# Reordering of the hand-over from cross attention to the gated FFN's attention on PE and Pool, and the first pair's weight and bias refresh

A Trainium2 kernel in raw Bass, reviewed for correctness before it was run.

## The reference

~~~python
import numpy as np
import jax
import jax.numpy as jnp
def _softmax(x, axis=-1):
    return jax.nn.softmax(x, axis=axis)
def _gelu(x):
    return jax.nn.gelu(x, approximate=True)
def _silu(x):
    return jax.nn.silu(x)
def _sigmoid(x):
    return jax.nn.sigmoid(x)
def _layernorm(x, axis=-1, eps=1e-05):
    m = jnp.mean(x, axis=axis, keepdims=True)
    v = jnp.var(x, axis=axis, keepdims=True)
    return (x - m) / jnp.sqrt(v + eps)
def _scatter_add(tgt, idx, src, axis=0):
    return tgt.at[idx].add(src)
def _segment_sum(src, seg, n):
    return jax.ops.segment_sum(src, seg, n)
kernel_name = 'mk_flamingo_gated_d1_seqx_r8_f0e491'
def setup_inputs(seed: int=0):
    np.random.seed(seed)
    _w = jnp.asarray
    def _rec_inputs():
        import jax
        import jax.numpy as jnp
        _rk = jax.random.key(seed)
        x = 7.22e-05 + 1 * jax.random.normal(jax.random.fold_in(_rk, 1), (4, 256, 256), jnp.float32)
        _lenS = 256 - jax.random.randint(jax.random.fold_in(_rk, 7), (4,), 0, max(1, 256 // 4) + 1, jnp.int32)
        _lenS2 = 256 - jax.random.randint(jax.random.fold_in(_rk, 8), (4,), 0, max(1, 256 // 4) + 1, jnp.int32)
        _ctx_512P = jax.random.normal(jax.random.fold_in(_rk, 11), (4, 16, 64), jnp.float32)
        _ctx_512c = jax.random.dirichlet(jax.random.fold_in(_rk, 511), 0.3 * jnp.ones((16,), jnp.float32), (4, 256))
        _ctx_512t = jnp.einsum('bsk,bkd->bsd', _ctx_512c, _ctx_512P)
        _ctx_512t = _ctx_512t * jax.lax.rsqrt(jnp.mean(jnp.square(_ctx_512t)) + 1e-12) * 0.953939
        ctx_512 = -0.000514642 + 1.00011 * (_ctx_512t + 0.3 * jax.random.normal(jax.random.fold_in(_rk, 611), (4, 256, 64), jnp.float32))
        _g = jax.random.normal(jax.random.fold_in(_rk, 9001), (2, 1), jnp.float32)
        _g = jnp.sign(_g) * jnp.maximum(jnp.abs(_g), 1.0) + (_g == 0) * 1.0
        g_xattn = _g[0]
        g_ffn = _g[1]
        return (x, ctx_512, g_xattn, g_ffn)
    x, ctx_512, g_xattn, g_ffn = _rec_inputs()
    def _L0_xattn_setup():
        import jax, jax.numpy as jnp
        import numpy as np
        N_HEADS = 16
        N_KV_HEADS = 4
        ROPE_THETA = 10000.0
        EPS = 1e-05
        def _rms_norm(x, w):
            var = jnp.mean(x * x, axis=-1, keepdims=True)
            return x * jax.lax.rsqrt(var + EPS) * w
        def _rope_sin_cos(T, head_dim, dtype):
            inv_freq = 1.0 / ROPE_THETA ** (jnp.arange(0, head_dim, 2, dtype=jnp.float32) / head_dim)
            t = jnp.arange(T, dtype=jnp.float32)
            freqs = jnp.outer(t, inv_freq)
            emb = jnp.concatenate([freqs, freqs], -1)
            return (jnp.sin(emb).astype(dtype)[None, None], jnp.cos(emb).astype(dtype)[None, None])
        def _rotate_half(x):
            h = x.shape[-1] // 2
            x1, x2 = (x[..., :h], x[..., h:])
            return jnp.concatenate([-x2, x1], axis=-1)
        key = jax.random.key(seed)
        ks = jax.random.split(key, 6)
        B, T, C = (2, 256, 256)
        Ckv = C // N_HEADS * N_KV_HEADS
        return {'q': jax.random.normal(ks[0], (B, T, C), jnp.float32), 'k': jax.random.normal(ks[1], (B, T, Ckv), jnp.float32), 'v': jax.random.normal(ks[2], (B, T, Ckv), jnp.float32), 'q_norm_w': jnp.ones((C,), jnp.float32), 'k_norm_w': jnp.ones((Ckv,), jnp.float32), 'w_out': jax.random.normal(ks[3], (C, C), jnp.float32) * C ** (-0.5)}
    _L0_xattn_all = _L0_xattn_setup()
    _L0_xattn_in = {k: v for k, v in _L0_xattn_all.items() if k in ('q_norm_w', 'k_norm_w', 'w_out')}
    del _L0_xattn_all
    def _L0_ffn_setup():
        import jax, jax.numpy as jnp
        import numpy as np
        import math
        B, S, D = (2, 256, 256)
        H, HD = (16, 128)
        E, I = (4, 256)
        TOP_K = 2
        ROPE_THETA = 10000.0
        def _layernorm(x, w, b):
            mu = jnp.mean(x, axis=-1, keepdims=True)
            var = jnp.mean(jnp.square(x - mu), axis=-1, keepdims=True)
            return (x - mu) * jax.lax.rsqrt(var + 1e-05) * w + b
        def _rotate_half(x):
            x1, x2 = jnp.split(x, 2, axis=-1)
            return jnp.concatenate((-x2, x1), axis=-1)
        def _attention(h, wq, bq, wk, bk, wv, bv, wo, bo):
            b, s, _ = h.shape
            q = (h @ wq + bq).reshape(b, s, H, HD).transpose(0, 2, 1, 3)
            k = (h @ wk + bk).reshape(b, s, H, HD).transpose(0, 2, 1, 3)
            v = (h @ wv + bv).reshape(b, s, H, HD).transpose(0, 2, 1, 3)
            inv_freq = 1.0 / ROPE_THETA ** (jnp.arange(0, HD, 2, dtype=jnp.float32) / HD)
            freqs = jnp.arange(s, dtype=jnp.float32)[:, None] * inv_freq[None, :]
            emb = jnp.concatenate((freqs, freqs), axis=-1)
            cos = jnp.cos(emb)[None, None]
            sin = jnp.sin(emb)[None, None]
            q = q * cos + _rotate_half(q) * sin
            k = k * cos + _rotate_half(k) * sin
            scores = jnp.einsum('bhqd,bhkd->bhqk', q, k) / math.sqrt(HD)
            causal = jnp.tril(jnp.ones((s, s), bool))
            scores = jnp.where(causal[None, None], scores, jnp.finfo(jnp.float32).min)
            probs = jax.nn.softmax(scores.astype(jnp.float32), axis=-1).astype(q.dtype)
            out = jnp.einsum('bhqk,bhkd->bhqd', probs, v)
            out = out.transpose(0, 2, 1, 3).reshape(b, s, H * HD)
            return out @ wo + bo
        def _moe(h, w_gate, we1, be1, we2, be2):
            b, s, d = h.shape
            x = h.reshape(-1, d)
            t = x.shape[0]
            raw = jax.nn.softmax(x @ w_gate, axis=-1)
            top_vals, top_idx = jax.lax.top_k(raw, TOP_K)
            w = jax.nn.softmax(top_vals, axis=-1)
            comb = jnp.zeros((t, E), x.dtype).at[jnp.arange(t)[:, None], top_idx].add(w)
            hmid = jax.nn.gelu(jnp.einsum('td,edi->tei', x, we1) + be1[None], approximate=False)
            eout = jnp.einsum('tei,eid->ted', hmid, we2) + be2[None]
            out = jnp.einsum('te,ted->td', comb, eout)
            return out.reshape(b, s, d)
        key = jax.random.key(seed)
        ks = jax.random.split(key, 20)
        s = 0.02
        p = {'hidden_states': jax.random.normal(ks[0], (B, S, D), jnp.float32), 'wq': jax.random.normal(ks[1], (D, H * HD), jnp.float32) * s, 'bq': jnp.zeros((H * HD,), jnp.float32), 'wk': jax.random.normal(ks[2], (D, H * HD), jnp.float32) * s, 'bk': jnp.zeros((H * HD,), jnp.float32), 'wv': jax.random.normal(ks[3], (D, H * HD), jnp.float32) * s, 'bv': jnp.zeros((H * HD,), jnp.float32), 'wo': jax.random.normal(ks[4], (H * HD, D), jnp.float32) * s, 'bo': jnp.zeros((D,), jnp.float32), 'ln1_w': jnp.ones((D,), jnp.float32), 'ln1_b': jnp.zeros((D,), jnp.float32), 'ln2_w': jnp.ones((D,), jnp.float32), 'ln2_b': jnp.zeros((D,), jnp.float32), 'w_gate': jax.random.normal(ks[5], (D, E), jnp.float32) * s, 'we1': jax.random.normal(ks[6], (E, D, I), jnp.float32) * s, 'be1': jnp.zeros((E, I), jnp.float32), 'we2': jax.random.normal(ks[7], (E, I, D), jnp.float32) * s, 'be2': jnp.zeros((E, D), jnp.float32)}
        return p
    _L0_ffn_all = _L0_ffn_setup()
    _L0_ffn_in = {k: v for k, v in _L0_ffn_all.items() if k in ('wq', 'bq', 'wk', 'bk', 'wv', 'bv', 'wo', 'bo', 'ln1_w', 'ln1_b', 'ln2_w', 'ln2_b', 'w_gate', 'we1', 'be1', 'we2', 'be2')}
    del _L0_ffn_all
    return {'x': x, 'ctx_512': ctx_512, 'g_xattn': g_xattn, 'g_ffn': g_ffn, 'L0_xattn_q_norm_w': _L0_xattn_in['q_norm_w'], 'L0_xattn_k_norm_w': _L0_xattn_in['k_norm_w'], 'L0_xattn_w_out': _L0_xattn_in['w_out'], 'L0_ffn_wq': _L0_ffn_in['wq'], 'L0_ffn_bq': _L0_ffn_in['bq'], 'L0_ffn_wk': _L0_ffn_in['wk'], 'L0_ffn_bk': _L0_ffn_in['bk'], 'L0_ffn_wv': _L0_ffn_in['wv'], 'L0_ffn_bv': _L0_ffn_in['bv'], 'L0_ffn_wo': _L0_ffn_in['wo'], 'L0_ffn_bo': _L0_ffn_in['bo'], 'L0_ffn_ln1_w': _L0_ffn_in['ln1_w'], 'L0_ffn_ln1_b': _L0_ffn_in['ln1_b'], 'L0_ffn_ln2_w': _L0_ffn_in['ln2_w'], 'L0_ffn_ln2_b': _L0_ffn_in['ln2_b'], 'L0_ffn_w_gate': _L0_ffn_in['w_gate'], 'L0_ffn_we1': _L0_ffn_in['we1'], 'L0_ffn_be1': _L0_ffn_in['be1'], 'L0_ffn_we2': _L0_ffn_in['we2'], 'L0_ffn_be2': _L0_ffn_in['be2']}
def reference(x, ctx_512, g_xattn, g_ffn, L0_xattn_q_norm_w, L0_xattn_k_norm_w, L0_xattn_w_out, L0_ffn_wq, L0_ffn_bq, L0_ffn_wk, L0_ffn_bk, L0_ffn_wv, L0_ffn_bv, L0_ffn_wo, L0_ffn_bo, L0_ffn_ln1_w, L0_ffn_ln1_b, L0_ffn_ln2_w, L0_ffn_ln2_b, L0_ffn_w_gate, L0_ffn_we1, L0_ffn_be1, L0_ffn_we2, L0_ffn_be2):
    import jax
    import jax.numpy as jnp
    def _L0_xattn_ref(q, k, v, q_norm_w, k_norm_w, w_out):
        import jax, jax.numpy as jnp
        import numpy as np
        N_HEADS = 16
        N_KV_HEADS = 4
        ROPE_THETA = 10000.0
        EPS = 1e-05
        def _rms_norm(x, w):
            var = jnp.mean(x * x, axis=-1, keepdims=True)
            return x * jax.lax.rsqrt(var + EPS) * w
        def _rope_sin_cos(T, head_dim, dtype):
            inv_freq = 1.0 / ROPE_THETA ** (jnp.arange(0, head_dim, 2, dtype=jnp.float32) / head_dim)
            t = jnp.arange(T, dtype=jnp.float32)
            freqs = jnp.outer(t, inv_freq)
            emb = jnp.concatenate([freqs, freqs], -1)
            return (jnp.sin(emb).astype(dtype)[None, None], jnp.cos(emb).astype(dtype)[None, None])
        def _rotate_half(x):
            h = x.shape[-1] // 2
            x1, x2 = (x[..., :h], x[..., h:])
            return jnp.concatenate([-x2, x1], axis=-1)
        B, T, C = q.shape
        hd = C // N_HEADS
        g = N_HEADS // N_KV_HEADS
        q = _rms_norm(q, q_norm_w)
        k = _rms_norm(k, k_norm_w)
        q = q.reshape(B, T, N_HEADS, hd).transpose(0, 2, 1, 3)
        k = k.reshape(B, T, N_KV_HEADS, hd).transpose(0, 2, 1, 3)
        v = v.reshape(B, T, N_KV_HEADS, hd).transpose(0, 2, 1, 3)
        sin, cos = _rope_sin_cos(T, hd, q.dtype)
        q = q * cos + _rotate_half(q) * sin
        k = k * cos + _rotate_half(k) * sin
        qg = q.reshape(B, N_KV_HEADS, g, T, hd)
        scale = 1.0 / jnp.sqrt(jnp.asarray(hd, q.dtype))
        scores = jnp.einsum('bgnqd,bgkd->bgnqk', qg, k) * scale
        causal = jnp.tril(jnp.ones((T, T), bool))
        scores = jnp.where(causal, scores, jnp.asarray(-1e+30, scores.dtype))
        attn = jax.nn.softmax(scores, axis=-1)
        out = jnp.einsum('bgnqk,bgkd->bgnqd', attn, v)
        out = out.reshape(B, N_HEADS, T, hd).transpose(0, 2, 1, 3).reshape(B, T, C)
        return out @ w_out.T
    def _L0_ffn_ref(hidden_states, wq, bq, wk, bk, wv, bv, wo, bo, ln1_w, ln1_b, ln2_w, ln2_b, w_gate, we1, be1, we2, be2):
        import jax, jax.numpy as jnp
        import numpy as np
        import math
        B, S, D = (2, 256, 256)
        H, HD = (16, 128)
        E, I = (4, 256)
        TOP_K = 2
        ROPE_THETA = 10000.0
        def _layernorm(x, w, b):
            mu = jnp.mean(x, axis=-1, keepdims=True)
            var = jnp.mean(jnp.square(x - mu), axis=-1, keepdims=True)
            return (x - mu) * jax.lax.rsqrt(var + 1e-05) * w + b
        def _rotate_half(x):
            x1, x2 = jnp.split(x, 2, axis=-1)
            return jnp.concatenate((-x2, x1), axis=-1)
        def _attention(h, wq, bq, wk, bk, wv, bv, wo, bo):
            b, s, _ = h.shape
            q = (h @ wq + bq).reshape(b, s, H, HD).transpose(0, 2, 1, 3)
            k = (h @ wk + bk).reshape(b, s, H, HD).transpose(0, 2, 1, 3)
            v = (h @ wv + bv).reshape(b, s, H, HD).transpose(0, 2, 1, 3)
            inv_freq = 1.0 / ROPE_THETA ** (jnp.arange(0, HD, 2, dtype=jnp.float32) / HD)
            freqs = jnp.arange(s, dtype=jnp.float32)[:, None] * inv_freq[None, :]
            emb = jnp.concatenate((freqs, freqs), axis=-1)
            cos = jnp.cos(emb)[None, None]
            sin = jnp.sin(emb)[None, None]
            q = q * cos + _rotate_half(q) * sin
            k = k * cos + _rotate_half(k) * sin
            scores = jnp.einsum('bhqd,bhkd->bhqk', q, k) / math.sqrt(HD)
            causal = jnp.tril(jnp.ones((s, s), bool))
            scores = jnp.where(causal[None, None], scores, jnp.finfo(jnp.float32).min)
            probs = jax.nn.softmax(scores.astype(jnp.float32), axis=-1).astype(q.dtype)
            out = jnp.einsum('bhqk,bhkd->bhqd', probs, v)
            out = out.transpose(0, 2, 1, 3).reshape(b, s, H * HD)
            return out @ wo + bo
        def _moe(h, w_gate, we1, be1, we2, be2):
            b, s, d = h.shape
            x = h.reshape(-1, d)
            t = x.shape[0]
            raw = jax.nn.softmax(x @ w_gate, axis=-1)
            top_vals, top_idx = jax.lax.top_k(raw, TOP_K)
            w = jax.nn.softmax(top_vals, axis=-1)
            comb = jnp.zeros((t, E), x.dtype).at[jnp.arange(t)[:, None], top_idx].add(w)
            hmid = jax.nn.gelu(jnp.einsum('td,edi->tei', x, we1) + be1[None], approximate=False)
            eout = jnp.einsum('tei,eid->ted', hmid, we2) + be2[None]
            out = jnp.einsum('te,ted->td', comb, eout)
            return out.reshape(b, s, d)
        a = _attention(_layernorm(hidden_states, ln1_w, ln1_b), wq, bq, wk, bk, wv, bv, wo, bo)
        h = hidden_states + a
        m = _moe(_layernorm(h, ln2_w, ln2_b), w_gate, we1, be1, we2, be2)
        return h + m
    x = x + jnp.tanh(g_xattn[0]) * _L0_xattn_ref(_layernorm(x, axis=-1), ctx_512, ctx_512, L0_xattn_q_norm_w, L0_xattn_k_norm_w, L0_xattn_w_out)
    x = x + jnp.tanh(g_ffn[0]) * _L0_ffn_ref(_layernorm(x, axis=-1), L0_ffn_wq, L0_ffn_bq, L0_ffn_wk, L0_ffn_bk, L0_ffn_wv, L0_ffn_bv, L0_ffn_wo, L0_ffn_bo, L0_ffn_ln1_w, L0_ffn_ln1_b, L0_ffn_ln2_w, L0_ffn_ln2_b, L0_ffn_w_gate, L0_ffn_we1, L0_ffn_be1, L0_ffn_we2, L0_ffn_be2)
    return x
_drawn_inputs = setup_inputs
def setup_inputs(seed=0):
    import zlib
    import numpy as np
    out = dict(_drawn_inputs(seed))
    spreads = {'L0_xattn_q_norm_w': (1.0, 0.2),
     'L0_xattn_k_norm_w': (1.0, 0.2),
     'L0_ffn_bq': (0.0, 0.469),
     'L0_ffn_bk': (0.0, 0.602),
     'L0_ffn_bv': (0.0, 0.1),
     'L0_ffn_bo': (0.0, 0.1),
     'L0_ffn_ln1_w': (1.0, 0.2),
     'L0_ffn_ln1_b': (0.0, 0.1),
     'L0_ffn_ln2_w': (1.0, 0.2),
     'L0_ffn_ln2_b': (0.0, 0.1),
     'L0_ffn_be1': (0.0, 0.1),
     'L0_ffn_be2': (0.0, 0.1)}
    factors = {}
    for name, (base, spread) in spreads.items():
        noise = np.random.default_rng([zlib.crc32(name.encode()), seed]).standard_normal(out[name].shape)
        drawn = base * np.exp(spread * noise) if base else spread * noise
        out[name] = jnp.asarray(drawn.astype(out[name].dtype))
    for name, factor in factors.items():
        out[name] = (out[name] * factor).astype(out[name].dtype)
    return out
~~~

## The kernel before

This version deadlocked:

~~~text
DeadlockException: Deadlock detected!
simulate(): machine quiescent with 20 timeline(s) still parked — deadlock:
  core 0 I-1542: parked on SemWait { wait: SyncWait { sync_type: semaphore, id: 145, ant_name: Some("hT_half"), wait_mode: sem_ge_imm, wait_value: Some(1), wait_reg: None }, receive_overhead_ns: 8 }
  core 0 I-1544: parked on DeviceAcquire { device: Engine { engine: Activation, component: WAIT_STAGE }, role: OTHER, parts: DeviceParts { mask: 65535, mode: 0 } }
  core 0 I-1546: parked on DeviceAcquire { device: Engine { engine: Activation, component: WAIT_STAGE }, role: OTHER, parts: DeviceParts { mask: 65535, mode: 0 } }
  core 0 I-1548: parked on DeviceAcquire { device: Engine { engine: Activation, component: WAIT_STAGE }, role: OTHER, parts: DeviceParts { mask: 65535, mode: 0 } }
  core 0 I-2670: parked on SemWait { wait: SyncWait { sync_type: semaphore, id: 131, ant_name: Some("m7_pe"), wait_mode: sem_ge_imm, wait_value: Some(12), wait_reg: None }, receive_overhead_ns: 11 }
  core 0 I-4755: parked on DeviceAcquire { device: Engine { engine: PE, component: WAIT_STAGE }, role: OTHER, parts: DeviceParts { mask: 65535, mode: 0 } }
  core 0 I-4755: parked on SemWait { wait: SyncWait { sync_type: semaphore, id: 169, ant_name: Some("rope_done"), wait_mode: sem_ge_imm, wait_value: Some(2), wait_reg: None }, receive_overhead_ns: 29 }
[cut]
~~~

Parts that the change does not touch are left out, as marked.

~~~python
from contextlib import ExitStack
import numpy as np
import concourse.bass as bass
from concourse import mybir
F32 = mybir.dt.float32
F32R = mybir.dt.float32r
BF16 = mybir.dt.bfloat16
I32 = mybir.dt.int32
U16 = mybir.dt.uint16
ALU = mybir.AluOpType
ACT = mybir.ActivationFunctionType
AX = mybir.AxisListType
P = 128
B, S, D = 4, 256, 256
NT = B * S // P
KT = D // P
XH, XG, XD = 16, 4, 16
XS = 8
XP = 12
VP = 32
TLAG, VLAG = 3, 5
H, HD = 16, 128
NP = H // 2
U = 2 * B
NU = NP * U
LEAD = 6
E, I, IT = 4, 256, 2
NE = E * IT
WE_CUT = (KT * E * I + NE * D) // NP
BIG = 1e30
EPS = 1e-5
RSQRT_SEED = 1597463007.0
C_ID, C_MASK, C_XCOS, C_XSIN, C_RCOSQ, C_RSINQ, C_RCOSK, C_RSINK, C_TIE = 0, 128, 384, 416, 448, 704, 960, 1216, 1472
C_END = 1488
B_BQ, B_BK, B_L1W, B_L1B, B_L2W, B_L2B, B_BE1, B_END = 0, 16, 32, 34, 36, 38, 40, 48
R_QW, R_KW, R_BO, R_GX, R_GF, R_END = 0, 256, 320, 576, 577, 578
W_Q, W_K, W_V = 0, 1, 2
def build_kernel(nc, x, ctx_in, cst, cols, rows, bv, wqkv, wo, w_out_t, w_gate, be2, we, out):
    with ExitStack() as stack:
        def sb(name, shape, dt=F32):
            return stack.enter_context(nc.sbuf_tensor(name, shape, dt))
        def ps(name, shape=(P, 512), dt=F32):
            return stack.enter_context(nc.psum_tensor(name, list(shape), dt))
        def sem(name):
            return stack.enter_context(nc.semaphore(name))
# ... lines 46 to 77 left out
        QT = room[:, 0:4 * NT * P].rearrange("p (c n) -> p c n", c=4)
        V = sb("V", [P, NT, 256])
# ... lines 80 to 83 left out
        PR = probs[:, 0:2, :]
# ... lines 85 to 97 left out
        G = sb("G", [P, 2, 512])
        GH = o_parts[:, :, :].rearrange("p m (k n) -> p m k n", k=IT)
        GL = qk_parts[:, :, :].rearrange("p m (k n) -> p m k n", k=IT)
# ... lines 101 to 109 left out
        WC = sb("WC", [P, 2, 2, P])
        WS = sb("WS", [P, 2, 2, P])
# ... lines 112 to 116 left out
        WKC = sb("WKC", [P, 2, 64])
        WKS = sb("WKS", [P, 2, 64])
# ... lines 119 to 124 left out
        S_B = bank[0:2]
        PT_B = bank[2:4]
        O_B = bank[4:6]
# ... lines 128 to 156 left out
        NPX = XP * B
# ... lines 158 to 175 left out
        def chunk_at(j):
            return (j + LEAD) % 4, (j + LEAD) // 4 % 2
        def v_event(i, j):
            return j % 2 == 1 and (not isinstance(i, int) or (i < NP and 2 < B * i + (j + 3) // 2 < B * NP))
# ... lines 180 to 194 left out
        def _(sp):
# ... lines 196 to 213 left out
            def swap(n, q):
                sp.wait_ge(s["chunk_sin"], n + 1)
                sp.dma_start(qk_sw[q][0:64, :], qk_t[q][64:128, :]).then_inc(s[f"d_sw{q}"], 16)
                sp.dma_start(qk_sw[q][64:128, :], qk_t[q][0:64, :]).then_inc(s[f"d_sw{q}"], 16)
            for n in range(LEAD):
                swap(n, n % 4)
            def step(i, j):
                if unit(i, j, -LEAD):
                    swap(U * i + j + LEAD, (j + LEAD) % 4)
                if unit(i, j, 1):
                    sp.wait_ge(s["b_split"], U * i + j)
# ... lines 225 to 236 left out
        def _(pool):
# ... lines 238 to 245 left out
            pool.wait_ge(s["d_rows"], 16)
            pool.wait_ge(s["d_cst"], 16)
            for t in range(2):
                def table(col, heads):
                    return cst_sb[:, col + t * XD:col + (t + 1) * XD].unsqueeze(1).to_broadcast([P, heads, XD])
                w = rows_sb[:, R_KW:R_KW + 64].rearrange("p (h d) -> p h d", d=XD)
                c, sn = table(C_XCOS, 4), table(C_XSIN, 4)
                wks = WKS[:, t, :].rearrange("p (h d) -> p h d", d=XD)
                pool.tensor_tensor(WKC[:, t, :].rearrange("p (h d) -> p h d", d=XD), w, c, ALU.mult).then_inc(s["wtab_ready"], 1)
                pool.tensor_tensor(wks[:, :, 0:8], w[:, :, 8:16], sn[:, :, 0:8], ALU.mult).then_inc(s["wtab_ready"], 1)
                pool.tensor_tensor(wks[:, :, 8:16], w[:, :, 0:8], sn[:, :, 8:16], ALU.mult).then_inc(s["wtab_ready"], 1)
            for X in range(2):
                for t in range(2):
                    c = cst_sb[:, C_XCOS + t * XD:C_XCOS + (t + 1) * XD].unsqueeze(1).to_broadcast([P, 8, XD])
                    sn = cst_sb[:, C_XSIN + t * XD:C_XSIN + (t + 1) * XD].unsqueeze(1).to_broadcast([P, 8, XD])
                    w = rows_sb[:, R_QW + X * P:R_QW + (X + 1) * P].rearrange("p (h d) -> p h d", d=XD)
                    ws = WS[:, X, t, :].rearrange("p (h d) -> p h d", d=XD)
                    pool.tensor_tensor(WC[:, X, t, :].rearrange("p (h d) -> p h d", d=XD), w, c, ALU.mult)
                    pool.tensor_tensor(ws[:, :, 0:8], w[:, :, 8:16], sn[:, :, 0:8], ALU.mult)
                    last = pool.tensor_tensor(ws[:, :, 8:16], w[:, :, 0:8], sn[:, :, 8:16], ALU.mult)
            link(last)
            def prep(b, X):
                if X == 0:
                    pool.wait_ge(s["qn_ready"], b + 1)
                if b:
                    pool.wait_ge(s["m6_pe"], m6["Q", b - 1, X, 1] + 1)
                qv = qn[:, :, X * P:(X + 1) * P]
                q4 = qv.rearrange("p t (h d) -> p t h d", d=XD)
                g4 = qf2[:, :].rearrange("p (t h d) -> p t h d", t=2, d=XD)
                w4 = WS[:, X, :, :].rearrange("p t (h d) -> p t h d", d=XD)
                pool.tensor_tensor(qf[:, :].rearrange("p (t n) -> p t n", t=2), qv, WC[:, X, :, :], ALU.mult)
                for t in range(2):
                    pool.tensor_tensor(g4[:, t, :, 0:8], q4[:, t, :, 8:16], w4[:, t, :, 0:8], ALU.mult)
                    last = pool.tensor_tensor(g4[:, t, :, 8:16], q4[:, t, :, 0:8], w4[:, t, :, 8:16], ALU.mult)
                link(last)
                link(pool.tensor_tensor(qf[:, :], qf[:, :], qf2[:, :], ALU.add))
                part = qpack[:, X, :, :, :, :].rearrange("p t h s d -> p (t h) s d")
                f = qf[:, :].rearrange("p (n d) -> p n d", d=XD)
                r = qr[:, :].rearrange("p (n d) -> p n d", d=XD)
                link(pool.tensor_copy(part[:, :, 0, :], f))
                link(pool.tensor_tensor(r, f, part[:, :, 0, :], ALU.subtract))
                link(pool.tensor_copy(part[:, :, 3, :], r))
                link(pool.tensor_tensor(r, r, part[:, :, 3, :], ALU.subtract))
                pool.tensor_copy(part[:, :, 6, :], r).then_inc(s["q_parts"], 1)
                pool.wait_ge(s["q_parts"], 2 * b + X + 1)
            def low_qk(c, p):
                r, k = divmod(c, 2)
                col = B_BQ + 16 * k + 2 * p + r
                pool.tensor_copy(qk_bias[:, c:c + 1], cols_sb[:, bass.ds(col, 1)]).then_inc(s["wqk_bias"], 1)
                pool.wait_ge(s["wqk_half"], 4 * p + c + 1)
                pool.tensor_tensor(wqkL[:, c], stg[:, k, :, r * HD:(r + 1) * HD], wqkH[:, c].bitcast(F32),
                                   ALU.subtract).then_inc(s["wqk_ready"], 1)
            def low_v(p):
                pool.wait_ge(s["wv_half"], p + 1)
                pool.tensor_tensor(wvL[:, :, :], stg[:, W_V, :, :], wvH[:, :, :].bitcast(F32), ALU.subtract).then_inc(s["wv_ready"], 1)
            def low_o(p):
                pool.wait_ge(s["wo_half"], p + 1)
                pool.tensor_tensor(woL[:, :, :], stgo[:, :, :], woH[:, :, :].bitcast(F32), ALU.subtract).then_inc(s["wo_ready"], 1)
            prep(0, 0)
            prep(0, 1)
            pool.wait_ge(s["d_ctx"], 16)
            for b in range(B):
                if b == 0:
                    pool.wait_ge(s["va_ready"], 1)
                pool.tensor_copy(v_slots[:, 2 * XG * b:2 * XG * (b + 1), 0:XD], ctx_sb[:, 2 * b:2 * b + 2, :].rearrange("p t (g d) -> p (t g) d", d=XD)).then_inc(s["va_ready"], 1)
            prep(1, 0)
            prep(1, 1)
            prep(2, 0)
            prep(2, 1)
            prep(3, 0)
            prep(3, 1)
            pool.wait_ge(s["d_wqkv"], 16)
            pool.wait_ge(s["d_cols"], 16)
            for c in range(4):
                r, k = divmod(c, 2)
                pool.tensor_copy(wqkH[:, c], stg[:, k, :, r * HD:(r + 1) * HD]).then_inc(s["wqk_half"], 1)
                low_qk(c, 0)
            pool.tensor_copy(wvH[:, :, :], stg[:, W_V, :, :]).then_inc(s["wv_half"], 1)
            low_v(0)
            pool.wait_ge(s["d_wo"], 16)
            pool.tensor_copy(woH[:, :, :], stgo[:, :, :]).then_inc(s["wo_half"], 1)
            low_o(0)
            def hidden_low(b):
                if b < B - 1:
                    pool.wait_ge(s["hH_ready"], b + 1)
                else:
                    pool.wait_ge(s["hH_half"], 1)
                cut = slice(256 * b, 256 * (b + 1))
                parts = slice(0, KT if b < B - 1 else 1)
                pool.tensor_tensor(hL[:, parts, cut], hT[:, parts, :], hH[:, parts, cut].bitcast(F32), ALU.subtract).then_inc(s["h_ready"], 1)
                y = yacc[:, 2 * b:2 * b + 2, :]
                if b < B - 1:
                    pool.wait_ge(s["res_ready"], b + 1)
                else:
                    for t in range(2):
                        n = 2 * b + t
                        pool.tensor_scalar(yacc[:, n, :], x_sb[:, n, :], mv[:, n, 0:1], small[:, 116 + t:117 + t], ALU.subtract, ALU.mult).then_inc(s["res_ready"], 1)
                    pool.wait_ge(s["res_ready"], B + 1)
                pool.tensor_tensor(y, y, rows_sb[:, R_BO:R_BO + D].unsqueeze(1).to_broadcast([P, 2, D]), ALU.add).then_inc(s["yacc_init"], 1)
            def rope_add(n, sw_count, q, c, g):
                pool.wait_ge(s["chunk_cos"], n + 1)
                pool.wait_ge(s[f"d_sw{q}"], sw_count)
                v = QT[:, c, 512 * g:512 * (g + 1)]
                pool.tensor_tensor(v, v, qk_sw[q], ALU.subtract).then_inc(s["rope_done"], 1)
            for b in range(B - 1):
                hidden_low(b)
            def head_biases(i, slot):
                pool.tensor_copy(bv_pair[:, slot, :], bv_cols[:, bass.ds(2 * i, 2)]).then_inc(s["bv_ready"], 1)
            def split(i, j):
                pool.wait_ge(s["b_norm"], U * i + j + 1)
                if unit(i, j, 2):
                    pool.wait_ge(s[f"d_pt{j % 2}"], 16 * (4 * i + j // 2))
                pool.tensor_copy(halves[:, j % 2, :, :], PR[:, j % 2, 0:384].bitcast(U16).rearrange("p (n h) -> p h n", h=2)).then_inc(s["b_split"], 1)
            pool.wait_ge(s["d_bv"], 16)
            pool.wait_ge(s["nh_ready"], B)
            rope_add(0, 32, 0, 0, 0)
            hidden_low(B - 1)
            for n in range(1, LEAD):
                rope_add(n, 32 * (n // 4 + 1), n % 4, n % 4, n // 4)
                if n >= 4:
                    low_qk(n - 4, 1)
            def step(i, j):
                more = not (isinstance(i, int) and i >= NP - 1)
                if j == 4 and not (isinstance(i, int) and i >= NP):
                    if unit(i, j, 8):
                        pool.wait_ge(s["b_oL"], U * i - 4)
                    head_biases(i, 0)
                if j == 5 and not (isinstance(i, int) and i >= NP):
                    if unit(i, j, 8):
                        pool.wait_ge(s["b_oL"], U * i)
                    head_biases(i, 1)
                if more and j < 4:
                    if i:
                        low_qk(j, i + 1)
                    elif j < 2:
                        low_qk(j + 2, 1)
                if unit(i, j, 0):
                    split(i, j)
                if j == 5 and not (isinstance(i, int) and (i == 0 or i >= NP - 1)):
                    low_o(i)
                if more and j == 4:
                    low_v(i + 1)
                if j == 7 and not (isinstance(i, int) and i >= NP):
                    pool.wait_ge(s["we_half"], i + 1)
                    cut = bass.ds(WE_CUT * i, WE_CUT)
                    pool.tensor_tensor(weL[:, cut], stge[:, :], weH[:, cut].bitcast(F32), ALU.subtract).then_inc(s["we_ready"], 1)
                if j == 5 and isinstance(i, int) and i == NP - 1:
                    low_o(i)
                if unit(i, j, -LEAD):
                    c, g = chunk_at(j)
                    rope_add(U * i + j + LEAD, 32 * (2 * i + (j + LEAD) // 4 + 1), (j + LEAD) % 4, c, g)
            unrolled_steps(step)
            def hidden_low2(b):
                pool.wait_ge(s["c_hH"], b + 1)
                cut = slice(256 * b, 256 * (b + 1))
                pool.tensor_tensor(hL[:, :, cut], h2T[:, :, cut], hH[:, :, cut].bitcast(F32), ALU.subtract).then_inc(s["c_h"], 1)
            def middle_low(n):
                pool.wait_ge(s["c_gH"], n + 1)
                pool.tensor_tensor(GL[:, (n // 2) % 2, n % 2, :], G[:, n % 2, :], GH[:, (n // 2) % 2, n % 2, :].bitcast(F32),
                                   ALU.subtract).then_inc(s["c_gL"], 1)
            hidden_low2(0)
            hidden_low2(1)
            for n in range(2 * NE):
                if n in (2, 4):
                    hidden_low2(1 + n // 2)
                middle_low(n)
        @block.scalar
        def _(act):
            act.dma_start(ctx_sb[:, :, :], ctx_v).then_inc(s["d_ctx"], 16)
            act.dma_start(rows_sb[:, :], rows.to_broadcast([P, R_END])).then_inc(s["d_rows"], 16)
            act.wait_ge(s["d_ctx"], 16)
            for t in range(NT):
                ins = act.activation(kf2[:, t, :], ctx_sb[:, t, :], ACT.Square, accum_out=small[:, 8 + t:9 + t])
                ins.then_inc(s["ssk_done"], 1)
            act.wait_ge(s["d_rows"], 16)
            act.activation(small[:, 96:98], rows_sb[:, R_GX:R_GX + 2], ACT.Tanh).then_inc(s["tanh_done"], 1)
            def q_evac(b, X, t):
                n = m6["Q", b, X, t]
                act.wait_ge(s["m6_pe"], n + 1)
                if b:
                    act.wait_ge(s["st_pe"], XP * (b - 1) + 6 * (X + 1))
                act.activation(qT[:, X, t, :, :].rearrange("p h n -> p (h n)"), bank_bf[0][:, :], ACT.Copy).then_inc(s["m6_free"], 1)
            def o_evac(b):
                act.wait_ge(s["m6_pe"], m6["OT", b] + 1)
                act.activation(onT[:, :, :, :].rearrange("p k t n -> p (k t n)"), bank[6][:, :], ACT.Copy).then_inc(s["m6_free"], 1)
            def hidden_t(b):
                act.wait_ge(s["m7_pe"], m7["NT", b] + 1)
                act.wait_ge(s["h_ready"], b)
                for k in range(KT):
                    ins = act.activation(hT[:, k, :], bank[7][:, 256 * k:256 * (k + 1)], ACT.Identity, bias=cols_sb[:, B_L1B + k:B_L1B + k + 1],
                                         scale=cols_sb[:, B_L1W + k:B_L1W + k + 1])
                    ins.then_inc(s["hT_done"], 1)
                act.wait_ge(s["hT_done"], KT)
                act.memzero(small[:, 110:111]).then_inc(s["m7_free"], 1)
            def h_high(b):
                if b < B - 2:
                    act.wait_ge(s["hT_ready"], b + 1)
                act.activation(hH[:, :, 256 * b:256 * (b + 1)], hT[:, :, :], ACT.Copy).then_inc(s["hH_ready"], 1)
            def oT_evac(m):
                act.wait_ge(s["pv_pe"], m + 1)
                if m >= 2:
                    act.wait_ge(s["o_pe"], m - 1)
                act.activation(oT[:, m % 2, :], bank[4][:, 0:256], ACT.Copy).then_inc(s["oT_ready"], 1)
            def x_exp(p):
                m, z = divmod(p, 3)
                act.wait_ge(s["st_pe"], p + 1)
                if m >= 2:
                    act.wait_ge(s["pv_pe"], m - 1)
                act.activation(prob_slot(m, z), PT_B[p % 2][:, :], ACT.Exp).then_inc(s["s_exp"], 1)
            q_evac(0, 0, 0)
            q_evac(0, 0, 1)
            for p in range(NPX + VLAG):
                b, k = divmod(p, XP)
                if p < NPX:
                    if k in (3, 4):
                        q_evac(b, 1, k - 3)
                    if k == 8 and b:
                        o_evac(b - 1)
                    if k in (9, 10) and b + 1 < B:
                        q_evac(b + 1, 0, k - 9)
                if TLAG <= p < NPX + TLAG:
                    x_exp(p - TLAG)
                if k == 7 and b >= 2:
                    h_high(b - 2)
                if p >= 7 and p % 3 == 1:
                    oT_evac((p - 7) // 3)
            hidden_t(B - 2)
            h_high(B - 2)
            o_evac(B - 1)
            def last_h_high():
                cut = slice(256 * (B - 1), 256 * B)
                act.wait_ge(s["hT_half"], 1)
                act.activation(hH[:, 0, cut], hT[:, 0, :], ACT.Copy).then_inc(s["hH_half"], 1)
                act.wait_ge(s["m7_free"], m7["NT", B - 1] + 1)
                act.activation(hH[:, 1, cut], hT[:, 1, :], ACT.Copy).then_inc(s["hH_ready"], 1)
            def v_out(m, b):
                act.wait_ge(s["v_pe"], m + 1)
                act.activation(V[:, 2 * b:2 * b + 2, :].rearrange("p t n -> p (t n)"), bank[6][:, :], ACT.Copy).then_inc(s["v_ready"], 1)
            def high_qk(i, c):
                if c == 0:
                    act.wait_ge(s["d_wqkv"], 16 * (i + 2))
                act.wait_ge(s["chunk_pe"], U * i + c + 5)
                r, k = divmod(c, 2)
                act.activation(wqkH[:, c], stg[:, k, :, r * HD:(r + 1) * HD], ACT.Copy).then_inc(s["wqk_half"], 1)
            v_out(0, 0)
            v_out(1, 1)
            last_h_high()
            v_out(2, 2)
            high_qk(0, 0)
            high_qk(0, 1)
            def step(i, j):
                T = U * i + j
# ... lines 498 to 524 left out
                if more and j < 4:
                    if i if isinstance(i, int) else True:
                        high_qk(i, j)
                    elif j < 2:
                        high_qk(0, j + 2)
                if j == 5 and not (isinstance(i, int) and (i == 0 or i >= NP)):
# ... lines 531 to 575 left out
        def _(dve):
# ... lines 577 to 596 left out
            SM = lambda a, n: small[:, a:a + n]
# ... lines 598 to 833 left out
            maxima(0, 0)
            for n in range(4, LEAD):
                rope(n)
            dve.wait_ge(s["yacc_init"], B)
# ... lines 838 to 840 left out
            def step(i, j):
                T = U * i + j
# ... lines 843 to 845 left out
                c, g = chunk_at(j)
                if unit(i, j, -LEAD):
                    if 2 <= j < 6:
                        dve.wait_ge(s["wqk_bias"], 4 * (i + 1) + j - 2 + 1)
                    rope_sin(T + LEAD, (j + LEAD) % 4, c, O_B[q], True)
                    rope_cos(O_B[q], c, groups[g])
                last = isinstance(i, int) and i == NP
# ... lines 853 to 949 left out
        def _(pe):
# ... lines 951 to 1017 left out
                    pe.matmul(by_head, kT[:, b, g, 0:P], qT[:, h // 8, 0, h % 8:h % 8 + 4, :], start=True, stop=False)
                    pe.matmul(by_head, mask_bf, ident_bf.unsqueeze(1).to_broadcast([P, 4, P]), start=False, stop=False)
                    for n in range(4):
                        ins = pe.matmul(by_head[:, n, :], nxm[:, m % 3, n:n + 1].to_broadcast([P, P]), ident_bf, start=False, stop=(n == 3))
                else:
                    by_keys = PT_B[p % 2][:, :].rearrange("p (k h n) -> p k h n", k=2, h=2)
                    first = 2 * (z - 1)
                    for kt in range(2):
                        pe.matmul(by_keys[:, kt, :, :], kT[:, b, g, kt * P:(kt + 1) * P],
                                  qT[:, h // 8, 1, h % 8 + first:h % 8 + first + 2, :], start=(kt == 0), stop=False)
                    pe.matmul(by_keys[:, 1, :, :], mask_bf, ident_bf.unsqueeze(1).to_broadcast([P, 2, P]), start=False, stop=False)
                    for n in range(2):
                        ins = pe.matmul(by_keys[:, :, n, :], nxm[:, m % 3, 4 + first + n:5 + first + n].to_broadcast([P, P]),
                                        ident_bf.unsqueeze(1).to_broadcast([P, 2, P]), start=False, stop=(n == 1))
                ins.then_inc(s["st_pe"], 1)
            def x_values(m):
                b, g = divmod(m, XG)
                pe.wait_ge(s["s_exp"], 3 * m + 3)
                if m == 0:
                    pe.wait_ge(s["va_ready"], 1 + B)
                else:
                    pe.wait_ge(s["oT_ready"], m)
                for kt, t in ((0, 0), (0, 1), (1, 1)):
                    for n in range(4):
                        z, c = (0, n) if t == 0 else (1 + n // 2, 2 * kt + n % 2)
                        ins = pe.matmul(bank[4][32 * n:32 * (n + 1), t * P:(t + 1) * P], v_slots[:, XG * (2 * b + kt) + g, :],
                                        prob_slot(m, z)[:, c * P:(c + 1) * P], start=(kt == 0), stop=(kt == t))
                ins.then_inc(s["pv_pe"], 1)
            def o_turn(m):
                pe.wait_ge(s["oT_ready"], m + 1)
                if m:
                    pe.wait_ge(s["o_done"], 2 * m)
                for t in range(2):
                    ins = pe.transpose(bank[5][:, t * P:(t + 1) * P], oT[:, m % 2, t * P:(t + 1) * P], ident)
                ins.then_inc(s["o_pe"], 1)
            def three(outp, pairs):
                n = 3 * len(pairs)
                m = 0
                for (aH, aL), (bH, bL) in pairs:
                    for l, r in ((aH, bL), (aL, bH), (aH, bH)):
                        ins = pe.matmul(outp, l, r, start=(m == 0), stop=(m == n - 1))
                        m += 1
                return ins
            def project_first(n, halves=(0, 1)):
                for k in halves:
                    l, r = (wqkH[:, n, k, :], wqkL[:, n, k, :]), (hH[:, k, 0:512], hL[:, k, 0:512])
                    for m, (a, b) in enumerate(((0, 1), (1, 0), (0, 0))):
                        ins = pe.matmul(first_bank(n)[:, :], l[a], r[b], start=(k == 0 and m == 0), stop=(k == 1 and m == 2))
                if 1 in halves:
                    ins.then_inc(s["chunk_pe"], 1)
            k_turn(0)
            q_turn(0, 0, 0)
            k_turn(1)
            q_turn(0, 0, 1)
            k_turn(2)
            k_turn(3)
            for p in range(NPX + VLAG):
                b, k = divmod(p, XP)
                if p < NPX:
                    x_scores(p)
                    if k in (3, 4):
                        q_turn(b, 1, k - 3)
                    if k == 8 and b:
                        out_turn(b - 1)
                    if k == 9 and b:
                        out_project(b - 1)
                    if k in (9, 10) and b + 1 < B:
                        q_turn(b + 1, 0, k - 9)
                if TLAG <= p < NPX + TLAG:
                    x_turned(p - TLAG)
                if p == NPX + TLAG - 1:
                    pe.wait_ge(s["h_ready"], 2)
                    pe.wait_ge(s["wqk_ready"], 4)
                    pe.wait_ge(s["s_max"], NPX - 1)
                    project_first(0)
                if k == 5 and b >= 2:
                    norm_turn(b - 2)
                if p >= 9 and p % 3 == 0:
                    o_turn((p - 9) // 3)
                if p >= 7 and p % 3 == 1:
                    x_values((p - 7) // 3)
            def project_qk(n, q, c, g, guard):
                if guard:
                    pe.wait_ge(s["chunk_cos"], n - 1)
                cut = slice(512 * g, 512 * (g + 1))
                three(O_B[q][:, :], [((wqkH[:, c, k, :], wqkL[:, c, k, :]), (hH[:, k, cut], hL[:, k, cut])) for k in range(KT)]).then_inc(s["chunk_pe"], 1)
            def project_v(m, b, guard):
                if guard:
                    pe.wait_ge(s["v_ready"], m)
                for t in range(2):
                    cut = slice((2 * b + t) * P, (2 * b + t + 1) * P)
                    ins = three(bank[6][:, 256 * t:256 * (t + 1)], [((hH[:, k, cut], hL[:, k, cut]), (wvH[:, k, :], wvL[:, k, :])) for k in range(KT)])
                ins.then_inc(s["v_pe"], 1)
            def scores(i, j):
                T = U * i + j
                b, r = j // 2, j % 2
                pe.wait_ge(s["rope_done"], U * i + 4 * (j // 4) + 2 * r + 2)
                if unit(i, j, 2):
                    pe.wait_ge(s["b_max"], T - 1)
                first, second, both = (slice(256 * b + x, 256 * b + y) for x, y in ((0, P), (P, 2 * P), (0, 2 * P)))
                pe.matmul(S_B[j % 2][:, 0:P], QT[:, 2 * r, first], QT[:, 2 * r + 1, first], start=True, stop=True)
                pe.matmul(S_B[j % 2][:, P:3 * P], QT[:, 2 * r, second], QT[:, 2 * r + 1, both], start=True, stop=True).then_inc(s["b_s"], 1)
            norm_turn(B - 2)
            pe.wait_ge(s["s_max"], NPX)
            o_turn(NPX // 3 - 1)
            project_first(1, (0,))
            out_turn(B - 1)
            project_first(1, (1,))
            out_project(B - 1)
            pe.wait_ge(s["s_exp"], NPX)
            project_first(2)
            pe.wait_ge(s["wv_ready"], 1)
            pe.wait_ge(s["m6_free"], len(M6))
            project_v(0, 0, False)
            project_v(1, 1, True)
            scores(0, 0)
            norm_turn(B - 1)
            project_first(3)
            pe.wait_ge(s["h_ready"], 3)
            project_v(2, 2, True)
            pe.wait_ge(s["m7_free"], len(M7))
            pe.wait_ge(s["h_ready"], B)
            pe.wait_ge(s["hL_half"], 1)
            project_qk(4, 0, 0, 1, False)
            project_qk(5, 1, 1, 1, False)
            def step(i, j):
                T = U * i + j
                q = j % 2
                early = isinstance(i, int) and (T == 0 or T > NU - LEAD)
                if unit(i, j, 0) and not early:
                    scores(i, j)
                if isinstance(i, int) and NU - LEAD <= T < NU - 1:
                    scores(*divmod(T + 1, U))
                if unit(i, j, -LEAD):
                    if 2 <= j < 6:
                        pe.wait_ge(s["wqk_ready"], 4 * (i + 1) + j - 2 + 1)
                    c, g = chunk_at(j)
                    project_qk(T + LEAD, q, c, g, True)
                if unit(i, j, 4):
                    u = (j - 4) % U
                    b, r = u // 2, u % 2
                    pe.wait_ge(s["b_merge"], T - 3)
                    pe.wait_ge(s["v_ready"], 4 * i + (j - 4) // 2 + 1)
                    if unit(i, j, 6):
                        pe.wait_ge(s["b_oL"], T - 5)
                    pe.matmul(value_bank(j)[:, 0:256], V[:, 2 * b, r * HD:(r + 1) * HD], PTs[:, q, 0:256], start=True, stop=False)
                    pe.matmul(value_bank(j)[:, P:256], V[:, 2 * b + 1, r * HD:(r + 1) * HD], PTs[:, q, 256:384], start=False, stop=True).then_inc(s["b_pv"], 1)
                if v_event(i, j):
                    m = (j + 3) // 2
                    pe.wait_ge(s["wv_ready"], i + m // B + 1)
                    project_v(B * i + m, m % B, True)
                if j % 2 == 0 and unit(i, j, 6):
                    mo = (j - 6) // 2
                    pe.wait_ge(s["b_oL"], 8 * i + 2 * mo + 2)
                    pe.wait_ge(s["wo_ready"], i + mo // 4 + 1)
                    if not (isinstance(i, int) and (i == 0 and mo == 0 or B * i + mo == NU // 2 - 1)):
                        pe.wait_ge(s["b_yadd"], 4 * i + mo)
                    for t in range(2):
                        ins = three(output_bank(B * i + mo)[:, 256 * t:256 * (t + 1)],
                                    [((oH[:, mo % 2, r, t * P:(t + 1) * P], oL[:, mo % 2, r, t * P:(t + 1) * P]), (woH[:, r, :], woL[:, r, :])) for r in range(2)])
                    ins.then_inc(s["b_wo"], 1)
            def second_turn(b):
                pe.wait_ge(s["c_nh"], b + 1)
                if b:
                    pe.wait_ge(s["c_hT"], b)
                for k in range(KT):
                    for t in range(2):
                        ins = pe.transpose(bank[4][:, (2 * k + t) * P:(2 * k + t + 1) * P], second_nh[b % 2][:, t, k * P:(k + 1) * P], ident)
                ins.then_inc(s["c_tr"], 1)
            def step_and_turns(i, j):
                step(i, j)
                if isinstance(i, int) and i == NP and j in (3, 5):
                    second_turn((j - 3) // 2)
            steps(pe, step_and_turns)
            def middle_part(n, first, size):
                c, m = divmod(n, NE)
                cut = slice(512 * c + first, 512 * c + first + size)
                return three(bank[n % 2][:, first:first + size],
                             [((we1H[:, k, m * P:(m + 1) * P], we1L[:, k, m * P:(m + 1) * P]), (hH[:, k, cut], hL[:, k, cut])) for k in range(KT)])
            def middle(n):
                if n >= 2:
                    pe.wait_ge(s["c_gelu"], n - 1)
                if n == NE:
                    pe.wait_ge(s["c_h"], B)
                middle_part(n, 0, 512).then_inc(s["c_mid"], 1)
            def expert_out(m):
                c, e = divmod(m, E)
                pe.wait_ge(s["c_gL"], 2 * m + 2)
                if m < 2:
                    pe.wait_ge(s["b_yadd"], NU // 2)
                for hf in range(2):
                    if m >= 2:
                        pe.wait_ge(s["c_acc"], 2 * (m - 2) + hf + 1)
                    for t in range(2):
                        cut = slice((2 * hf + t) * P, (2 * hf + t + 1) * P)
                        ins = three(out_bank(m, hf)[:, 256 * t:256 * (t + 1)],
                                    [((GH[:, m % 2, k, cut], GL[:, m % 2, k, cut]), (we2H[:, 2 * e + k, :], we2L[:, 2 * e + k, :])) for k in range(IT)])
                    ins.then_inc(s["c_exp_pe"], 1)
            pe.wait_ge(s["we_ready"], NP)
            for b in range(2):
                pe.wait_ge(s["c_h"], b + 1)
                for n in range(2):
                    ins = middle_part(n, 256 * b, 256)
                    if b:
                        ins.then_inc(s["c_mid"], 1)
            second_turn(2)
            middle(2)
            second_turn(3)
            middle(3)
            pe.wait_ge(s["c_hT"], B)
            pe.wait_ge(s["d_small"], 16)
            pe.wait_ge(s["b_yadd"], NU // 2)
            for k in range(KT):
                for b in range(B):
                    ins = pe.matmul(bank[5][32 * b:32 * (b + 1), 0:256], w_gate_sb[:, k, :], h2T[:, k, 256 * b:256 * (b + 1)],
                                    start=(k == 0), stop=(k == 1))
            ins.then_inc(s["c_logit"], 1)
            expert_out(0)
            pe.wait_ge(s["c_lgT"], 1)
            for t in range(2):
                ins = pe.transpose(bank[4][:, t * P:(t + 1) * P], nh[:, 0, t * P:(t + 1) * P], ident)
            ins.then_inc(s["c_lg_pe"], 1)
            expert_out(1)
            middle(4)
            middle(5)
            middle(6)
            for n in range(7, 2 * NE):
                middle(n)
                if n % 2:
                    expert_out((n - 3) // 2)
            expert_out(2 * E - 1)
def constants():
    f = np.float32
    c = np.zeros((P, C_END), f)
# ... lines 1252 to 1271 left out
def kernel(**inputs):
# ... lines 1273 to 1301 left out
    for name, v in arrays.items():
        args.append(nc.dram_tensor(name, v.shape, mybir.dt.from_np(v.dtype), kind="ExternalInput").ap())
    args.append(nc.dram_tensor("out_y", (B, S, D), F32, kind="ExternalOutput").ap())
# ... lines 1305 to 1308 left out
~~~

## The change

The change removes the wait cycle at the hand-over. Pool finishes the first two rotary chunks before it turns to the last batch's low hidden half, and PE transposes the last batch and projects chunk 3 before the first score product. In pair 0, the refresh of weight and bias columns 2 and 3 moves one step later on Pool, so that each follows the rotary add of the chunk that still uses the old column.

~~~diff
--- before.py
+++ after.py
@@ -357,12 +357,12 @@
                     pool.wait_ge(s[f"d_pt{j % 2}"], 16 * (4 * i + j // 2))
                 pool.tensor_copy(halves[:, j % 2, :, :], PR[:, j % 2, 0:384].bitcast(U16).rearrange("p (n h) -> p h n", h=2)).then_inc(s["b_split"], 1)
             pool.wait_ge(s["d_bv"], 16)
             pool.wait_ge(s["nh_ready"], B)
-            rope_add(0, 32, 0, 0, 0)
-            hidden_low(B - 1)
-            for n in range(1, LEAD):
+            for n in range(LEAD):
                 rope_add(n, 32 * (n // 4 + 1), n % 4, n % 4, n // 4)
+                if n == 1:
+                    hidden_low(B - 1)
                 if n >= 4:
                     low_qk(n - 4, 1)
             def step(i, j):
                 more = not (isinstance(i, int) and i >= NP - 1)
@@ -376,10 +376,10 @@
                     head_biases(i, 1)
                 if more and j < 4:
                     if i:
                         low_qk(j, i + 1)
-                    elif j < 2:
-                        low_qk(j + 2, 1)
+                    elif 1 <= j < 3:
+                        low_qk(j + 1, 1)
                 if unit(i, j, 0):
                     split(i, j)
                 if j == 5 and not (isinstance(i, int) and (i == 0 or i >= NP - 1)):
                     low_o(i)
@@ -1129,11 +1129,11 @@
             pe.wait_ge(s["wv_ready"], 1)
             pe.wait_ge(s["m6_free"], len(M6))
             project_v(0, 0, False)
             project_v(1, 1, True)
-            scores(0, 0)
             norm_turn(B - 1)
             project_first(3)
+            scores(0, 0)
             pe.wait_ge(s["h_ready"], 3)
             project_v(2, 2, True)
             pe.wait_ge(s["m7_free"], len(M7))
             pe.wait_ge(s["h_ready"], B)
~~~

## The check

The check is the build for the chip, then a run in the instruction-level simulator with its race detector on. The run must end, and the outputs must be finite and agree with the reference within bounds. The ways it can end:

A. it passes
B. a data race: two accesses to the same memory (SBUF, PSUM or DRAM) that nothing orders, a PSUM bank conflict among them
C. a semaphore race: a wait that different increments can meet, or an increment or clear that is not ordered with a wait and can change what the wait sees
D. deadlock or hang: instructions wait on each other for ever, whether the build finds the cycle, the simulator stops, or the run times out
E. NaN or inf turns up in an output or on the way
F. wrong values: finite, but they differ from the reference by more than the check allows
G. a read of memory that was never written or still holds another tile's data, or an access out of bounds
H. the build refuses the kernel: no space, an operand or instruction that the hardware rules do not allow, or a check of the builder such as low-precision accumulation
I. the chip stops the program with an error

## The review, before the run

**The old cycle.** PE sat in `scores(0, 0)` on `rope_done >= 2`. The second increment comes from `rope_add(1)`, which stood behind `hidden_low(B - 1)` on Pool. That call needs `hH_half`, so ACT needs `hT_half`. The parked wait `m7_pe >= 12` fits the last `norm_turn`, which PE had queued behind `scores(0, 0)`.

**The new prologue, engine by engine.**
- PE issues `norm_turn(B - 1)` and `project_first(3)` before `scores(0, 0)`. Neither needs `rope_done` in the visible code. `m7_pe` therefore reaches 12 and `chunk_pe` reaches 4 first.
- Pool runs `rope_add(0)` and `rope_add(1)`, needing `chunk_cos` 1 and 2 and 32 on each `d_sw`. No visible wait leads from these back to `hidden_low(B - 1)`.
- ACT runs `v_out(0,0)`, `v_out(1,1)` and then `last_h_high`. `project_v(2, 2, True)` waits for `v_ready >= 2`, which comes before `last_h_high`.
- PE then needs `h_ready >= 4` and `hL_half`. Pool gives the fourth `h_ready` after `hH_half`, with nothing from PE beyond `scores(0, 0)`.
- DVE's `maxima(0, 0)` gets its `b_s`. `rope(4)` and `rope(5)` follow chunks 4 and 5, and `yacc_init` reaches B before `rope_add(2)`. No cycle is visible.

**PSUM.** `scores(0, 0)` writes `S_B[0]`, which chunk 0 probably used. `rope_done >= 2` implies `chunk_cos >= 2`, so DVE has read chunks 0 and 1. `project_first(3)` no longer follows that wait. Its bank cannot be `bank[0]`, since the old order would have overwritten the scores. `s_exp >= NPX` frees both `PT_B` banks, the likely place for chunks 2 and 3. `first_bank` itself is not shown.

**Bias column reuse.** `low_qk(c, 1)` writes `qk_bias[:, c]` before its `wqk_half` wait, so only Pool's earlier waits protect chunk c+4.
- c = 0 and 1 follow `rope_add(4)` and `rope_add(5)` in the prologue.
- c = 2 now runs at step (0,1), after `rope_add(6)` at the end of step (0,0). c = 3 runs at (0,2), after `rope_add(7)`. The old placement came one step too early.
- For i >= 1, column j is rewritten at (i, j), and `rope_add(8i+j+4)` ran at (i, j-2) or in the previous trip. Safe.

**Counts.** `wqk_bias` and `wqk_ready` are 4 after setup, 6 after the prologue, 7 at Pool (0,1) and 8 at (0,2). DVE and PE ask for 5, 6, 7, 8 at j = 2, 3, 4, 5. `low_qk(2, 1)` needs `wqk_half >= 7`, from ACT's `high_qk(0, 2)` at (0,0). That needs `chunk_pe >= 7`, from PE's (0,0). For `low_qk(2, 1)`, every supplier stands in an earlier step.

**Buffers and flow checked.**
- `swap(4)` and `swap(5)` overwrite `qk_sw[0:2]`. Their `chunk_sin` follows `maxima(0, 0)`, hence `rope_done >= 2`. Safe.
- `rope_cos(8)` overwrites QT after `chunk_pe >= 9`; PE issued `scores(0, 2)` before that projection. Safe.
- `project_qk(6)` waits for `chunk_cos >= 5`, so chunk 4 has left `O_B[0]`. Safe.
- `T == 0` still skips scores in the loop, and T = 59 to 63 are each issued once. `b_s` counts hold.
- `res_ready` is 3 from the earlier batches plus 2 from Pool, matching B + 1.
- Arithmetic, shapes and dtypes are unchanged.

**Least trusted place.** `hidden_low(B - 1)` used to precede `rope_add(1)`, and so `scores(0, 0)` and `maxima(0, 0)`. It can now overlap `maxima(0, 0)` and `rope(4)` on DVE. Pool still reads `mv` and `small[:, 116 + t]` there, while DVE waits for `yacc_init` only afterwards. If hidden DVE code reuses those columns early, that is a race. The names suggest separate scratch, but the lines are not visible. The hidden `rope_sin` guard for `qk_sw[2]` is the second such place.

Chances: A 66%, B 13%, C 4%, D 10%, E 1%, F 3%, G 1%, H 1%, I 1%.

Forecast: A

## The result

The version passed the check. It also gave the right result on a Trainium2 chip.

## Why

**The cycle and its removal.**
- **PE, old order:** `scores(0, 0)` stood before `norm_turn(B - 1)`. PE was parked on `rope_done >= 2`, so the transpose behind it was never issued.
- **Pool, old order:** `hidden_low(B - 1)` stood between `rope_add(0, ...)` and the loop that gave `rope_add(1)`. It waits for `hH_half >= 1`, so the second `rope_done` could not come.
- **ACT:** `last_h_high` waits for `hT_half` before the copy that raises `hH_half`. The tool shows `hT_half >= 1` parked.
- **Closing link:** the tool also shows `m7_pe >= 12` parked. Reading 12 as the last `norm_turn` is an inference, because its body and the line that raises `hT_half` are left out.

In the new order PE issues `norm_turn(B - 1)` and `project_first(3)` before `scores(0, 0)`. Pool issues `rope_add(0)` and `rope_add(1)` before `hidden_low(B - 1)`. On the printed lines each move removes one edge of this cycle. Whether either would suffice alone was not run.

**Back edges after the move.** `project_v(2, 2, True)` waits for `v_ready >= 2`. ACT supplies that with `v_out(0, 0)` and `v_out(1, 1)`, which stand before `last_h_high()`. PE's wait for `h_ready >= B` comes after `scores(0, 0)`, and Pool reaches the fourth increment without needing anything later from PE.

**The bias column.** `low_qk` copies into `qk_bias[:, c:c + 1]` before it waits for `wqk_half`, so that wait protects only the weights. The protection on the printed lines is `pool.wait_ge(s["chunk_cos"], n + 1)` in an earlier `rope_add`.
- Chunk 6 has c = 2 and belongs to pair 0. Its `rope_add(6)` waits for `chunk_cos >= 7` at the end of step (0, 0).
- `elif 1 <= j < 3: low_qk(j + 1, 1)` writes column 2 at step (0, 1), after that wait. Column 3 follows `rope_add(7)` in the same way.
- The old `low_qk(j + 2, 1)` wrote column 2 at step (0, 0), when Pool had only waited for `chunk_cos >= 6`. If the rotary code on DVE reads that column, as the `wqk_bias` wait before `rope_sin` suggests, nothing printed ordered the write after chunk 6's read. The old version deadlocked, so this slip was not run to a verdict.

**Counts after the delay.** `wqk_bias` and `wqk_ready` are 6 after Pool's prologue, 7 at (0, 1) and 8 at (0, 2). DVE and PE ask for 7 and 8 at j = 4 and 5. `low_qk(2, 1)` needs `wqk_half >= 7`, which comes from `high_qk(0, 2)` after `chunk_pe >= 7`. PE gives that in its step (0, 0).

**Last batch on Pool.** `pool.wait_ge(s["nh_ready"], B)` stands before the rotary adds and so before `hidden_low(B - 1)`, which reads `mv` and `small[:, 116 + t]`. If DVE raises `nh_ready` after writing them, the read is ordered. `res_ready` reaches 3 + 2 = 5 = B + 1.

**PSUM and swap buffers.** `rope_add(1)` waits for `chunk_cos >= 2`, so `rope_done >= 2` means chunks 0 and 1 have been consumed before `scores(0, 0)` writes `S_B[0]`. `swap(4)` and `swap(5)` wait for `chunk_sin` at 5 and 6. By the names, DVE raises these in `rope(4)` and `rope(5)`, which stand after `maxima(0, 0)`; if `maxima` waits for the first scores, that is after the first two adds. Both bodies are left out.

**Not settled by the lines.** The bank from `first_bank(3)`, whatever keeps `swap(6)` off `qk_sw[2]` until `rope_add(2)` has read it (probably a guard in `rope_sin`), and later reuse of `mv` and `small` all rest on left-out code. For these, the passing run with the race detector is the evidence.

## On a chip

The Trainium skill's page "PSUM — Partial Sum Buffer" says that two engines on one bank and quadrant at once are not arbitrated, and that near the edge of the overlap reads can be wrong even with no error raised; the check's race detector, which counts a PSUM bank conflict as a race, reported none. The reported chip run was right, which covers the timing of that run and not every other.

## The review in hindsight

The forecast was right. The deciding step was walking the prologue engine by engine: "`m7_pe` therefore reaches 12 and `chunk_pe` reaches 4 first", followed by Pool's two adds and ACT's `v_out` calls ahead of `last_h_high`. The bias section was the other strong step. It saw that only Pool's earlier waits protect the column, and that the old placement was one step too early.

One argument was weak: "Its bank cannot be `bank[0]`, since the old order would have overwritten the scores." The old version parked in `scores(0, 0)`, before `project_first(3)`, so that order had never been shown to work and proves nothing about the bank. With `first_bank` left out, as the review itself noted, the point could only be marked open.

For its least trusted place, the review also passed over `pool.wait_ge(s["nh_ready"], B)`, which stands ahead of the moved call and probably orders the first writes of the statistics before Pool's reads. That wait does not answer the review's worry, which was a later reuse of those columns by DVE.

## What to carry to other kernels

When a deadlock is fixed by reordering, write each engine's queue in order and check, for each wait, that the engine supplying its increment has no wait ahead of that increment which depends, directly or through other engines, on something the waiting engine issues behind its own wait. Then look at buffers whose only protection was a wait the engine happened to have passed earlier; here a bias copy standing before its own function's wait depends on which rotary add came before it. Recount the semaphore values at each moved call against the consumers' trips, and do not take the order of a version that deadlocked as proof that its buffers were safe.
